# A change to a kernel

A Trainium2 kernel in raw Bass. Each change is traced through the code before it is run; then its result is given, and at the end why.

## The inputs

From the reference program:

~~~python
kernel_name = 'mk_hybrid_d2_jaxref_r8_4de81f'
~~~

The reference program's inputs, by name, type and shape:

~~~text
L0_attn_a_x: float32 [8, 256, 128]
L0_attn_a_W_r: float32 [128, 128]
L0_attn_a_b_r: float32 [128]
L0_attn_a_W_k: float32 [128, 128]
L0_attn_a_b_k: float32 [128]
L0_attn_a_W_v: float32 [128, 128]
L0_attn_a_b_v: float32 [128]
L0_attn_a_W_g: float32 [128, 128]
L0_attn_a_b_g: float32 [128]
L0_attn_a_W_o: float32 [128, 128]
L0_attn_a_b_o: float32 [128]
L0_attn_a_decay: float32 [16, 1, 1]
L0_attn_a_eta: float32 [16, 1, 1]
L0_attn_a_time_mix_r: float32 [1, 1, 128]
L0_attn_a_time_mix_k: float32 [1, 1, 128]
L0_attn_a_time_mix_v: float32 [1, 1, 128]
L0_attn_a_time_mix_g: float32 [1, 1, 128]
L0_attn_a_gn_weight: float32 [128]
L0_attn_a_gn_bias: float32 [128]
L0_attn_b_Wq: float32 [128, 512]
L0_attn_b_bq: float32 [512]
L0_attn_b_Wk: float32 [128, 128]
L0_attn_b_bk: float32 [128]
L0_attn_b_Wv: float32 [128, 512]
L0_attn_b_bv: float32 [512]
L0_attn_b_sink_scalars: float32 [64, 1, 1]
L0_attn_b_v_nulls: float32 [64, 8]
L0_attn_b_Wo: float32 [128, 128]
L0_attn_b_bo: float32 [128]
L0_ffn_Wqkv: float32 [6, 128, 3072]
L0_ffn_q_scale: float32 [6, 64]
L0_ffn_k_scale: float32 [6, 64]
L0_ffn_Wo: float32 [6, 1024, 128]
L0_ffn_ln_g: float32 [6, 128]
L0_ffn_ln_b: float32 [6, 128]
L0_ffn_W1: float32 [6, 128, 682]
L0_ffn_b1: float32 [6, 682]
L0_ffn_W2: float32 [6, 341, 128]
L0_ffn_b2: float32 [6, 128]
L1_attn_a_Wz: float32 [128, 128]
L1_attn_a_bz: float32 [128]
L1_attn_a_Wza: float32 [128, 128]
L1_attn_a_bza: float32 [128]
L1_attn_a_Wy: float32 [128, 128]
L1_attn_a_by: float32 [128]
L1_attn_a_Wya: float32 [128, 128]
L1_attn_a_bya: float32 [128]
L1_attn_a_norm_w: float32 [128]
L1_attn_a_lc_re: float32 [128]
L1_attn_a_lc_im: float32 [128]
L1_attn_b_wq: float32 [128, 128]
L1_attn_b_wk: float32 [128, 128]
L1_attn_b_wv: float32 [128, 128]
L1_attn_b_wo: float32 [128, 128]
L1_ffn_Wq: float32 [128, 128]
L1_ffn_Wk: float32 [128, 128]
L1_ffn_Wv: float32 [128, 128]
L1_ffn_Wo: float32 [128, 128]
L1_ffn_Wff: float32 [128, 128]
~~~

## The kernel

This version passes the check below. Parts that the changes do not touch are left out, as marked.

~~~python
from contextlib import ExitStack
import numpy as np
import concourse.bass as bass
from concourse import mybir
F32 = mybir.dt.float32
ALU = mybir.AluOpType
ACT = mybir.ActivationFunctionType
AX_X = mybir.AxisListType.X
ds = bass.ds
P = 128
B, T, C = 8, 256, 128
N = B * T
CH = 512
NCH = N // CH
DEPTH, FH, FD = 6, 16, 64
WIN = 32
# ... lines 17 to 19 left out
DIM = [min(P, DI - P * m) for m in range(-(-DI // P))]
UNITS_IN_BODY = 2
TILES = 2 * UNITS_IN_BODY
# ... lines 23 to 25 left out
def nth(turn, per_turn, j):
    return turn * per_turn + j + 1
def rotary_constants():
    half = np.arange(0, FD, 2, dtype=np.float32)
# ... lines 30 to 35 left out
    scale = base[None, :] ** power[:, None]
    scale = np.concatenate([scale, scale], -1)
# ... lines 38 to 82 left out
def program(nc, d, out, parts=ALL):
    ctx = ExitStack()
    with ctx:
        def sem(name):
            return ctx.enter_context(nc.semaphore(name))
        def sb(name, cols):
            return ctx.enter_context(nc.sbuf_tensor(name, [P, cols], F32))
# ... lines 90 to 94 left out
            def take(self, cols):
                got = arena[:, self.at:self.at + cols]
                self.at += cols
                assert self.at <= arena_cols, self.at
                return got
        XO = sb("XO", N)
        XN = sb("XN", N)
        ident = sb("ident", P)
        mean_w = sb("mean_w", P)
        eps = sb("eps", 4)
        PS = ctx.enter_context(nc.psum_tensor("PS", [P, 8, CH], F32))
# ... lines 106 to 108 left out
        XT = ffn.take(N)
# ... lines 110 to 127 left out
        KT = [attn.take(PAIRS * (WIN + T)).rearrange("p (m t) -> p m t", m=PAIRS) for _ in range(UNITS_IN_BODY)]
# ... lines 129 to 194 left out
        def wait_alone(eng, semaphore, count):
            if not isinstance(count, int):
                count = eng.compute_val(count)
            eng.wait_ge(phase_end, 0)
            eng.wait_ge(semaphore, count)
# ... lines 200 to 306 left out
            def scores(g, tt, s):
                uu, par = divmod(tt, 2)
                if s == 0:
                    wait_alone(pe, turned_copied, nth(g, TURN_PER, place_qk(tt, 3)) + 2)
                wait_alone(pe, scores_read, nth(g, SCORE_PER, 2 * tt + s))
                for m in range(PAIRS):
                    for w in range(4):
                        at = par * P + w * WIN
                        last = pe.matmul(PS[w * WIN:(w + 1) * WIN, SCORE + s, m * FD:(m + 1) * FD],
                                         qT[s * FD:(s + 1) * FD, m, w * WIN:(w + 1) * WIN],
                                         KT[uu % 2][s * FD:(s + 1) * FD, m, at:at + 2 * WIN],
                                         start=True, stop=True)
                last.then_inc(scores_ready, 1)
# ... lines 320 to 334 left out
            def heads(g, tt, final):
                par = tt % 2
                pe.wait_ge(turned_copied, nth(g, TURN_PER, place_probs(tt, 3 + par, final)) + 2)
                for j in range(2):
                    n = head_index(tt, j)
                    pe.wait_ge(o_copied, nth(g, HEAD_PER, n))
                    for m in range(4):
                        for s in range(2):
                            slot = s * PAIRS + 4 * j + m
                            h = 2 * (4 * j + m) + s
                            rows = slice(s * FD, (s + 1) * FD)
                            last = pe.matmul(PS[rows, HEAD + n % 2, m * P:(m + 1) * P],
                                             V[tt][:, h * FD:(h + 1) * FD], PT[:, slot, :],
                                             start=True, stop=True)
                            if par == 1:
                                last = pe.matmul(PS[rows, HEAD + n % 2, m * P:m * P + WIN],
                                                 V[tt - 1][:, h * FD:(h + 1) * FD], PTv[:, slot, :],
                                                 start=False, stop=True, skip_group_check=True)
                    last.then_inc(o_ready, 1)
# ... lines 354 to 389 left out
        def fa_scalar(act, run):
            def enter(unit, uu):
                act.activation(xs[uu][0:64, :], XT[0:64, ds(unit * T, T)], ACT.Copy)
                act.activation(xs[uu][64:128, 1:T], XT[64:128, ds(unit * T, T - 1)], ACT.Copy).then_inc(xs_ready, 1)
# ... lines 394 to 413 left out
            def copy_turned(g, tt):
                uu, par = divmod(tt, 2)
                for c in range(4):
# ... lines 417 to 419 left out
                    to = qT[:, m, :] if c < 2 else KT[uu % 2][:, m, WIN + par * P:WIN + (par + 1) * P]
# ... lines 421 to 437 left out
            def copy_heads(g, tt, j):
                uu, par = divmod(tt, 2)
# ... lines 440 to 449 left out
            def body(g, it, final):
                for tt in range(TILES):
                    further = not (final and tt + 2 >= TILES)
# ... lines 453 to 480 left out
        def fa_vector(dve, run):
# ... lines 482 to 524 left out
            def add_stream(g, it, uu):
                at = ds((it * UNITS_IN_BODY + uu) * T, T)
# ... lines 527 to 549 left out
        def fa_gpsimd(pool, run):
# ... lines 551 to 556 left out
            def rotate(g, tt, qk_turned):
                par = tt % 2
                for k in range(2):
                    part = slice(k * INNER, (k + 1) * INNER)
                    heads = lambda a: a[:, part].rearrange("p (h e) -> p h e", e=FD)
# ... lines 562 to 585 left out
        def ff_shift_scalar(act, run):
            for c in range(NCH):
                to = XN[64:128, c * CH:(c + 1) * CH].rearrange("p (b t) -> p b t", t=T)
                fr = XT[64:128, c * CH:(c + 1) * CH].rearrange("p (b t) -> p b t", t=T)
# ... lines 590 to 619 left out
        def ff_scalar(act, run, n):
# ... lines 621 to 623 left out
            for c in range(NCH):
                for m in range(M):
                    act.wait_ge(up_ready, nth(run, 2 * M * NCH, 2 * (M * c + m)))
                    act.activation(gl[0:DIM[m], c % 2, m, :], PS[0:DIM[m], 2 * m, :], ACT.Gelu,
                                   bias=fvec[0:DIM[m], 3 + m:4 + m]).then_inc(gelu_ready, 1)
# ... lines 629 to 779 left out
        def a0_vector(dve, n0):
# ... lines 781 to 852 left out
            for c in range(4):
                dve.tensor_tensor(
# ... lines 855 to 857 left out
                    .broadcast_to([P, part, HD8, HD8]), ALU.mult).then_inc(s_stat, 1)
# ... lines 859 to 884 left out
        def a0_scalar(act, n0):
# ... lines 886 to 891 left out
            act.activation(a0_head[:, 2:4], a0_head[:, 0:2], ACT.Sigmoid).then_inc(s_unit, 1)
            for k in range(4):
                for c in range(NCH):
                    act.wait_ge(s_proj, k * NCH + c + 1)
                    bank = PS[:, (k % 2) * 4 + c, :]
                    to = chunk(a0_out[:, k * N:(k + 1) * N], c) if k < 3 else chunk(a0_G, c)
                    act.activation(to, bank, ACT.Sigmoid if k in (0, 3) else ACT.Identity,
                                   bias=a0_vec[:, 4 + k:5 + k]).then_inc(s_act, 1)
            log_exp_tables(act)
            act.wait_ge(s_n2, 3)
            act.activation(a0_rn, a0_rn, ACT.Ln, scale=float(2 ** 24)).then_inc(s_rn, 1)
            act.wait_ge(s_rn, 1)
            act.activation(a0_rn, a0_rn, ACT.Exp, bias=eps[:, 1:2], scale=-0.5).then_inc(s_rn, 1)
            act.wait_ge(s_unit, 5)
            with act.Fori(0, T // STEPS) as turn:
                for q in range(STEPS):
                    g = turn * STEPS + q
                    n = turn * STEPS * 4 + 4 * q + 4
                    act.wait_ge(scan_step, turn * STEPS * 6 + 6 * q + 6)
# ... lines 911 to 914 left out
                    act.activation(a0_small[:, 1:2], a0_small[:, 0:1], ACT.Ln, bias=eps[:, 3:4],
                                   scale=1.0 / MAX_NORM2).then_inc(scan_norm, 1)
# ... lines 917 to 919 left out
                    act.activation(a0_F[:, ds(g + 1, 1)], a0_small[:, 2:3], ACT.Exp, scale=-0.5).then_inc(scan_norm, 1)
            act.wait_ge(s_stat, 9)
            act.activation(a0_small[:, 42:43], a0_small[:, 41:42], ACT.Ln, bias=eps[:, 0:1]).then_inc(s_rstd, 1)
            act.wait_ge(s_rstd, 1)
            act.activation(a0_small[:, 43:44], a0_small[:, 42:43], ACT.Exp, scale=-0.5).then_inc(s_rstd, 1)
# ... lines 925 to 988 left out
        def a1_scalar(act, n0):
# ... lines 990 to 998 left out
            for c in range(NCH):
# ... lines 1000 to 1003 left out
                act.activation(chunk(a1_S, c), PS[:, 4 + c, :], ACT.Ln, bias=eps[:, 2:3]).then_inc(a1_log, 1)
                act.wait_ge(a1_log, c + 1)
                act.activation(chunk(a1_S, c), chunk(a1_S, c), ACT.Exp, scale=-0.5).then_inc(a1_rms, 1)
# ... lines 1007 to 1056 left out
        GROUPS, HEADS_IN_GROUP, GROUP = 4, 4, 32
# ... lines 1058 to 1066 left out
        VGROUP = HEADS_IN_GROUP * 40
# ... lines 1068 to 1097 left out
        def mix_sync(sp):
            for k, name in enumerate(("Wq", "Wk", "Wv", "Wo", "Wff")):
                sp.dma_start(hd_w[k], d[f"L1_ffn_{name}"]).then_inc(hd_loaded, 16)
            sp.dma_start(hd_only, d["c_only"]).then_inc(hd_loaded, 16)
# ... lines 1102 to 1109 left out
        def mix_tensor(pe, run, call, n0):
            ln_tensor(pe, n0, XO)
            wait_alone(pe, hd_loaded, 16 * 6 * (run + 1))
            def batch(g, final):
                def scores(u):
                    if u >= 2:
                        wait_alone(pe, hd_exp, nth(g, PAIRS8, u - 2))
                    for s in range(2):
                        grp, v = divmod(2 * u + s, HEADS_IN_GROUP)
                        rows = slice(grp * GROUP, (grp + 1) * GROUP)
                        for t in range(2):
                            last = pe.matmul(PS[:, (u % 2) * 2 + s, t * T:(t + 1) * T],
                                             hd_m[v][rows, t * P:(t + 1) * P], hd_q[rows, :], start=True, stop=True)
                    last.then_inc(hd_scores, 1)
                def heads(u):
                    pe.wait_ge(hd_v_ready, nth(g, PAIRS8, u))
                    for s in range(2):
                        grp, v = divmod(2 * u + s, HEADS_IN_GROUP)
                        at = grp * VGROUP + v * GROUP
                        for t in range(2):
                            last = pe.matmul(PS[grp * GROUP:(grp + 1) * GROUP, 4, 0:T], hd_vm[:, t, at:at + GROUP],
                                             hd_e[u % 2][:, s, t, :], start=(v == 0 and t == 0),
                                             stop=(v == HEADS_IN_GROUP - 1 and t == 1), skip_group_check=True)
                    last.then_inc(hd_out, 1)
                wait_alone(pe, hd_masked, (g + 1) * HEADS_IN_GROUP)
                wait_alone(pe, hd_projected, (g + 1) * 3)
                scores(0)
                scores(1)
                for u in range(PAIRS8):
                    if u + 2 < PAIRS8:
                        scores(u + 2)
                    heads(u)
                    if u == PAIRS8 - 3 and not final:
                        project_tensor(pe, g + 1)
# ... lines 1144 to 1158 left out
        def project_scalar(act, g, b):
            act.wait_ge(hd_proj, g * 2)
            act.activation(hd_x, XN[:, ds(b * T, T)], ACT.Copy).then_inc(hd_entered, 1)
        def mix_scalar(act, run, call, n0):
# ... lines 1163 to 1174 left out
            def batch(g, b, final):
                if not final:
                    project_scalar(act, g + 1, b + 1)
                for u in range(PAIRS8):
                    act.wait_ge(hd_bias, nth(g, PAIRS8, u))
                    if u >= 2:
                        act.wait_ge(hd_out, nth(g, PAIRS8, u - 2))
                    for s in range(2):
                        for t in range(2):
                            st = hd_st[u % 2]
                            last = act.activation(hd_e[u % 2][:, s, t, :], PS[:, (u % 2) * 2 + s, t * T:(t + 1) * T],
                                                  ACT.Exp, bias=st[:, 4 + 2 * s + t:5 + 2 * s + t], scale=MIX_SCALE,
                                                  accum_out=st[:, 8 + 2 * s + t:9 + 2 * s + t])
                    last.then_inc(hd_exp, 1)
                if not final:
                    copy_projected(g + 1)
                act.wait_ge(hd_out, (g + 1) * PAIRS8)
                act.activation(hd_Z[:, ds(b * T, T)], PS[:, 4, 0:T], ACT.Copy).then_inc(hd_copied, 1)
# ... lines 1193 to 1197 left out
            for k in range(2):
# ... lines 1199 to 1202 left out
                for c in range(NCH):
                    act.wait_ge(tail_floor, nth(n, NCH, c))
                    act.activation(chunk(hd_rn, c), chunk(hd_rn, c), ACT.Ln, scale=float(C * 2 ** 24)).then_inc(tail_log, 1)
# ... lines 1206 to 1216 left out
        def mix_vector(dve, run, call, n0):
# ... lines 1218 to 1221 left out
            def batch(g, final):
                def shift(u):
                    st = hd_st[u % 2]
                    dve.wait_ge(hd_scores, nth(g, PAIRS8, u))
                    dve.tensor_reduce(st[:, 0:4], PS[:, (u % 2) * 2:(u % 2) * 2 + 2, :]
                                      .rearrange("p h (t q) -> p (h t) q", t=2), AX_X, ALU.max).then_inc(hd_max, 1)
                    dve.wait_ge(hd_max, nth(g, PAIRS8, u))
                    dve.tensor_scalar(st[:, 4:8], st[:, 0:4], -MIX_SCALE, None, ALU.mult).then_inc(hd_bias, 1)
                def values(u):
# ... lines 1231 to 1238 left out
                    at = grp * VGROUP + v * 40
                    to = hd_vm[:, :, at:at + 80].rearrange("p t (h x) -> p t h x", h=2)[:, :, :, 0:8]
                    fr = hd_v[:, :, u * 16:(u + 1) * 16].rearrange("p t (h x) -> p t h x", h=2)
                    rc = st[:, 12:16].rearrange("p (h t o) -> p t h o", h=2, o=1).broadcast_to([P, 2, 2, 8])
                    dve.tensor_tensor(to, fr, rc, ALU.mult).then_inc(hd_v_ready, 1)
# ... lines 1244 to 1281 left out
        def b1_sync(sp):
            for k, name in enumerate(("wq", "wk", "wv", "wo")):
                sp.dma_start(hd_w[k], d[f"b1_{name}"]).then_inc(hd_loaded, 16)
            sp.dma_start(hd_only, d["c_only"]).then_inc(hd_loaded, 16)
            sp.dma_start(b1_mask, d["c_causal"]).then_inc(hd_loaded, 16)
        def b1_tensor(pe, run, n0):
# ... lines 1288 to 1294 left out
            def batch(g, b, final):
                def scores(u):
                    if u >= 2:
                        wait_alone(pe, b1_added, nth(b, 2 * PAIRS8, 2 * (u - 2) + 1))
                    for s in range(2):
                        grp, v = divmod(2 * u + s, HEADS_IN_GROUP)
                        rows = slice(grp * GROUP, (grp + 1) * GROUP)
                        bank = (u % 2) * 2 + s
                        pe.matmul(PS[:, bank, 0:P], hd_m[v][rows, 0:P], b1_ks[rows, 0:P], start=True, stop=True)
                        last = pe.matmul(PS[:, bank, P:BLOCKS], hd_m[v][rows, P:T], b1_ks[rows, P:BLOCKS],
                                         start=True, stop=True)
                    last.then_inc(hd_scores, 1)
                def turn(u):
                    if u >= 1:
                        pe.wait_ge(b1_copied, nth(b, PAIRS8, u - 1))
                    pe.wait_ge(b1_probs, nth(b, PAIRS8, u))
                    for s in range(2):
                        for k, at in enumerate((0, 2, 1)):
                            last = pe.transpose(PS[:, 4 + s, at * P:(at + 1) * P],
                                                b1_e[u % 2][:, s, k * P:(k + 1) * P], ident[:])
                    last.then_inc(b1_turned, 1)
                def heads(u):
                    pe.wait_ge(b1_copied, nth(b, PAIRS8, u))
                    if u == 0:
                        pe.wait_ge(hd_v_ready, (g + 1) * PAIRS8)
                    for s in range(2):
                        grp, v = divmod(2 * u + s, HEADS_IN_GROUP)
                        rows = slice(grp * GROUP, (grp + 1) * GROUP)
                        at = grp * VGROUP + v * GROUP
                        turned_probs = b1_t[u % 2][:, s, :]
                        pe.matmul(PS[rows, 6, 0:T], hd_vm[:, 0, at:at + GROUP], turned_probs[:, 0:T],
                                  start=(v == 0), stop=False, skip_group_check=True)
                        last = pe.matmul(PS[rows, 6, P:T], hd_vm[:, 1, at:at + GROUP], turned_probs[:, T:BLOCKS],
                                         start=False, stop=(v == HEADS_IN_GROUP - 1), skip_group_check=True)
                    last.then_inc(hd_out, 1)
# ... lines 1330 to 1352 left out
        def b1_scalar(act, run, n0):
            ln_scalar(act, n0)
            wait_alone(act, ln_scaled, (n0 + 1) * NCH)
            def enter(g, b):
                act.wait_ge(hd_proj, g * 2)
                act.activation(hd_x, XN[:, ds(b * T, T)], ACT.Copy).then_inc(hd_entered, 1)
# ... lines 1359 to 1365 left out
            def batch(g, b, final):
# ... lines 1367 to 1370 left out
                if not final:
                    enter(g + 1, b + 1)
# ... lines 1373 to 1377 left out
                for u in range(PAIRS8):
# ... lines 1379 to 1381 left out
                    for s in range(2):
                        for t, (lo, hi) in enumerate(ROW_BLOCKS):
                            st = hd_st[u % 2]
                            last = act.activation(b1_e[u % 2][:, s, lo:hi], b1_s[u % 2][:, s, lo:hi], ACT.Exp,
                                                  bias=st[:, 4 + 2 * t + s:5 + 2 * t + s], scale=B1_SCALE,
# ... lines 1387 to 1394 left out
                act.activation(hd_Z[:, ds(b * T, T)], PS[:, 6, 0:T], ACT.Copy).then_inc(hd_copied, 1)
            enter(run * B + 1, 0)
            copy_projected(run * B + 1)
            with act.Fori(0, B - 1) as b:
                batch(run * B + b + 1, b, False)
            batch(run * B + B, B - 1, True)
        def b1_vector(dve, run, n0):
            ln_vector(dve, n0, XO, XN)
# ... lines 1403 to 1410 left out
            def batch(g, b, final):
                dve.wait_ge(hd_projected, g * 3 + 3)
                dve.wait_ge(hd_out, g * PAIRS8)
                for t in range(2):
                    to = hd_vm[:, t, :].rearrange("p (h x) -> p h x", x=40)[:, :, 0:8]
                    last = dve.tensor_copy(to, hd_v[:, t, :].rearrange("p (h x) -> p h x", x=8))
                last.then_inc(hd_v_ready, PAIRS8)
                def shift(u):
                    st, S = hd_st[u % 2], b1_s[u % 2]
# ... lines 1420 to 1423 left out
                    mask = b1_mask.rearrange("p (o j) -> p o j", o=1).broadcast_to([P, 2, 2 * P])
                    dve.tensor_copy(S[:, :, 2 * P:BLOCKS], banks[:, :, 2 * P:BLOCKS]).then_inc(b1_added, 1)
                    dve.tensor_tensor(S[:, :, 0:2 * P], banks[:, :, 0:2 * P], mask, ALU.add).then_inc(b1_added, 1)
                    dve.wait_ge(b1_added, nth(b, 2 * PAIRS8, 2 * u + 1))
                    for t, (lo, hi) in enumerate(ROW_BLOCKS):
                        dve.tensor_reduce(st[:, 2 * t:2 * t + 2], S[:, :, lo:hi], AX_X, ALU.max)\
# ... lines 1430 to 1433 left out
                def normalise(u):
# ... lines 1435 to 1440 left out
                    for s in range(2):
                        for t, (lo, hi) in enumerate(ROW_BLOCKS):
# ... lines 1443 to 1453 left out
            with dve.Fori(0, B - 1) as b:
                batch(run * B + b + 1, b, False)
            batch(run * B + B, B - 1, True)
            for c in range(NCH):
                dve.wait_ge(b1_lin, c + 1)
# ... lines 1459 to 1467 stand in the diff
        b0_wk = b0.take(2 * C)
        b0_wv = b0.take(BR * C)
        b0_wo = b0.take(C)
# ... lines 1471 to 1491 stand in the diff
        CT = XN[:].rearrange("p (t f) -> p t f", f=C)
        b0_loaded = sem("b0_loaded")
        b0_ones = sem("b0_ones")
        b0_tanh = sem("b0_tanh")
        b0_sinks = sem("b0_sinks")
# ... lines 1497 to 1500 left out
        b0_self = sem("b0_self")
        b0_floor = sem("b0_floor")
        b0_log = sem("b0_log")
        b0_rk_ready = sem("b0_rk_ready")
# ... lines 1505 to 1518 stand in the diff
        b0_ct_copied = sem("b0_ct_copied")
        b0_lin = sem("b0_lin")
        b0_x = sem("b0_x")
        PAIRS_QK = BR + 1
# ... lines 1523 to 1535 stand in the diff
            pe.wait_ge(ln_scaled, (n0 + 1) * NCH)
            for c in range(NCH):
                for i in range(ITEMS):
                    n = ITEMS * c + i
                    if n >= 8:
                        pe.wait_ge(b0_freed, n - 7)
                    if i < 2 * PAIRS_QK:
                        w = b0_wq[:, i * C:(i + 1) * C] if i < 2 * BR else b0_wk[:, (i - 2 * BR) * C:(i - 2 * BR + 1) * C]
                        pe.matmul(PS[:, n % 8, :], w, chunk(XN, c), start=True, stop=True).then_inc(b0_proj, 1)
                    else:
                        t = 4 * c + i - 2 * PAIRS_QK
                        pe.matmul(PS[:, n % 8, :], XN[:, t * P:(t + 1) * P], b0_wv, start=True, stop=True)\
                          .then_inc(b0_proj, 1)
            pe.wait_ge(b0_freed, ITEMS * NCH)
            for c in range(NCH):
# ... lines 1551 to 1594 stand in the diff
                last.then_inc(b0_ct_turned, 1)
            for c in range(NCH):
                pe.wait_ge(b0_ct_copied, c + 1)
                pe.matmul(PS[:, 4 + c, :], b0_wo, chunk(b0_ct, c), start=True, stop=True).then_inc(b0_lin, 1)
        def b0_scalar(act, n0):
            ln_scalar(act, n0)
            act.wait_ge(b0_loaded, B0_LOADS)
            act.activation(b0_sink[:, 0:BR * BH], b0_sink[:, 0:BR * BH], ACT.Tanh).then_inc(b0_tanh, 1)
            log_exp_tables(act)
            for c in range(NCH):
                act.wait_ge(b0_roped, PAIRS_QK * (c + 1))
                act.activation(chunk(b0_sq, c), chunk(b0_K, c), ACT.Square).then_inc(b0_ksq, 1)
            for c in range(NCH):
                act.wait_ge(b0_floor, c + 1)
                act.activation(chunk(b0_rk, c), chunk(b0_rk, c), ACT.Ln).then_inc(b0_log, 1)
                act.wait_ge(b0_log, c + 1)
# ... lines 1611 to 1647 stand in the diff
            for c in range(NCH):
                for j in range(PAIRS_QK):
                    n = ITEMS * c + 2 * j
                    to = chunk(b0_Q[:, j, :], c) if j < BR else chunk(b0_K, c)
                    tmp = b0_tmp[:, 0:CH]
                    m = PAIRS_QK * c + j
                    for k, half in enumerate((to, tmp)):
# ... lines 1655 to 1658 left out
                        dve.scalar_tensor_tensor(h3(half), h3(PS[:, (n + k) % 8, :]), b0_vec[:, 2 * j + k:2 * j + k + 1],
                                                 b0_tab[:, k:k + 1, :].broadcast_to([P, CH // T, T]),
                                                 ALU.add, ALU.mult).then_inc(b0_freed, 1)
                    dve.wait_ge(b0_freed, n + 2)
                    dve.tensor_tensor(to, to, tmp, ALU.add).then_inc(b0_roped, 1)
                for j in range(4):
                    n = ITEMS * c + 2 * PAIRS_QK + j
                    dve.wait_ge(b0_proj, n + 1)
                    if n == 2 * PAIRS_QK:
                        dve.wait_ge(b0_ones, 1)
                    dve.tensor_tensor(b0_V[:, 4 * c + j, :, 0:8], PS[:, n % 8, :].rearrange("p (h e) -> p h e", e=8),
# ... lines 1670 to 1672 left out
                dve.tensor_scalar(chunk(b0_rk, c), PS[:, c, :], 1e-6, None, ALU.max).then_inc(b0_floor, 1)
            for c in range(NCH):
                dve.wait_ge(b0_rk_ready, c + 1)
# ... lines 1676 to 1757 stand in the diff
                dve.wait_ge(b0_lin, c + 1)
# ... lines 1759 to 1771 stand in the diff
        block = ctx.enter_context(nc.Block())
        K, n0, run, plan, calls = 1, 0, 0, [], {"ffn": 0, "mix": 0}
        for part in parts:
# ... lines 1775 to 1781 left out
        @block.sync
        def _(sp):
# ... lines 1784 to 1799 left out
        @block.tensor
        def _(pe):
# ... lines 1802 to 1818 left out
            store_tensor(pe)
        @block.scalar
        def _(act):
# ... lines 1822 to 1828 stand in the diff
                                        (hd_exp, PAIRS8), (hd_out, PAIRS8), (hd_copied, 1)):
                act.sem_inc(semaphore, of_batch)
            load_scalar(act)
            meet(act, 1)
# ... lines 1833 to 1845 left out
                    b1_scalar(act, run, n0)
                meet(act, K + 1)
            store_scalar(act)
# ... lines 1849 to 1857 stand in the diff
            for semaphore, of_batch in ((hd_masked, HEADS_IN_GROUP), (hd_max, PAIRS8), (hd_bias, PAIRS8),
                                        (hd_recip, PAIRS8), (hd_v_ready, PAIRS8)):
                dve.sem_inc(semaphore, of_batch)
            dve.sem_inc(stream_added, 1)
# ... lines 1862 to 1877 left out
        @block.gpsimd
        def _(pool):
# ... lines 1880 to 1887 left out
def laid_out(inputs):
# ... lines 1889 to 1895 left out
    for m, rows in enumerate(DIM):
# ... lines 1897 to 1904 left out
    for k, name in enumerate("rkvg"):
# ... lines 1906 to 1913 left out
    for k, name in enumerate(("bza", "bz", "bya", "by", "norm_w", "lc_re", "lc_im")):
# ... lines 1915 to 1929 left out
    d["b0_vectors"] = v
    by_head = lambda m: m.reshape(-1, 4, 16, 8).transpose(0, 2, 1, 3).reshape(-1, 4 * C)
    d["b0_Wv"], d["b0_bv"], d["b0_nulls"] = by_head(a["L0_attn_b_Wv"]), by_head(a["L0_attn_b_bv"]), by_head(a["L0_attn_b_v_nulls"])
    d["b0_sinks"] = a["L0_attn_b_sink_scalars"].reshape(4, 16).T.reshape(1, 64)
# ... lines 1934 to 1946 left out
~~~

## The check

Each version is built for the chip and then run in the instruction-level simulator with its race detector on. The run must end, and the outputs must be finite and agree with the reference within bounds. A version can fail by a data race, a semaphore race, a deadlock, NaN or inf, wrong values, a read of memory that it has not written, or a refusal by the build. The simulator fills memory that was never written with NaN and refuses most reads of bytes that still belong to an earlier tile.

## Change 1, to the kernel above

~~~diff
--- before.py
+++ after.py
@@ -1459,9 +1459,11 @@
                 dve.tensor_tensor(chunk(XO, c), chunk(XO, c), PS[:, c, :], ALU.add)
         BR, BH = 4, 16
         UNITS = BH
-        QUAD = 4
-        QUADS = UNITS // QUAD
-        STAGES = UNITS // 2
+        PAIRS_B0 = UNITS // 2
+        STAGES = UNITS // 4
+        BLOCK_KEYS = ((0, 0), (1, 1), (0, 1))
+        CHUNKS = len(BLOCK_KEYS) * PAIRS_B0
+        VROW = BR * BH * 9
         SIG = float(np.pi / np.sqrt(3.0))
         b0 = Space(0)
         b0_wq = b0.take(2 * BR * C)
@@ -1471,21 +1473,23 @@
         b0_vec = b0.take(16)
         b0_bv = b0.take(BR * C)
         b0_ones8 = b0.take(P)
-        b0_only = b0.take(BH)
+        b0_only = b0.take(4)
         b0_tab = b0.take(2 * T).rearrange("p (k t) -> p k t", k=2)
         b0_tri = b0.take(P)
         b0_sink = b0.take(2 * BR * BH)
         b0_null = b0.take(BR * C)
         b0_Q = b0.take(BR * N).rearrange("p (r t) -> p r t", r=BR)
         b0_K = b0.take(N)
-        b0_V = b0.take(2 * B * BR * BH * 9).rearrange("p (t h e) -> p t h e", h=BR * BH, e=9)
-        b0_KM = [b0.take(T) for _ in range(2 * QUAD)]
-        b0_m = [b0.take(3 * CH) for _ in range(2)]
+        b0_vflat = b0.take(2 * B * VROW)
+        b0_V = b0_vflat.rearrange("p (t h e) -> p t h e", h=BR * BH, e=9)
+        b0_KM = [b0.take(T) for _ in range(2)]
+        b0_qb = [b0.take(BR * T).rearrange("p (r t) -> p r t", r=BR) for _ in range(2)]
+        b0_vb = [b0.take(2 * VROW + 32) for _ in range(2)]
         b0_w = b0.take(8 * 3 * CH).rearrange("p (u j) -> p u j", u=8)
-        b0_sg = [b0.take(3 * CH) for _ in range(2)]
-        b0_den = b0.take(2 * QUAD * BR)
-        b0_ctx = b0.take(2 * QUAD * BR * 8)
-        b0_tmp = b0_sg[0]
+        b0_ho = [b0.take(T) for _ in range(2)]
+        b0_den = b0.take(4 * BR)
+        b0_ctx = b0.take(4 * BR * 8)
+        b0_tmp = b0.take(CH)
         b0_rk = b0_w.rearrange("p u j -> p (u j)")[:, 0:N]
         b0_sq = b0_w.rearrange("p u j -> p (u j)")[:, N:2 * N]
         b0_ct = b0_Q.rearrange("p r t -> p (r t)")[:, 0:N]
@@ -1505,14 +1509,15 @@
         b0_kn = sem("b0_kn")
         b0_km = sem("b0_km")
         b0_scores = sem("b0_scores")
-        b0_min = sem("b0_min")
+        b0_entered = sem("b0_entered")
         b0_e = sem("b0_e")
         b0_l = sem("b0_l")
         b0_soft = sem("b0_soft")
-        b0_sigm = sem("b0_sigm")
+        b0_weight = sem("b0_weight")
         b0_masked = sem("b0_masked")
-        b0_weight = sem("b0_weight")
         b0_out = sem("b0_out")
+        b0_evac = sem("b0_evac")
+        b0_turned = sem("b0_turned")
         b0_ctx_step = sem("b0_ctx_step")
         b0_done = sem("b0_done")
         b0_ct_turned = sem("b0_ct_turned")
@@ -1523,13 +1528,17 @@
         ITEMS = 2 * PAIRS_QK + 4
         def b0_sync(sp):
             loads = [(b0_wq, "b0_Wq"), (b0_wk, "b0_Wk"), (b0_wv, "b0_Wv"), (b0_wo, "L0_attn_b_Wo"),
-                     (b0_vec, "b0_vectors"), (b0_ones8, "c_ones8"), (b0_only, "c_only16"), (b0_tri, "c_tri"),
+                     (b0_vec, "b0_vectors"), (b0_ones8, "c_ones8"), (b0_only, "c_only"), (b0_tri, "c_tri"),
                      (b0_tab.rearrange("p k t -> p (k t)"), "c_rope")]
             for to, name in loads:
                 sp.dma_start(to, d[name]).then_inc(b0_loaded, 16)
             for to, name in ((b0_bv, "b0_bv"), (b0_sink[:, 0:BR * BH], "b0_sinks"), (b0_null, "b0_nulls")):
                 sp.dma_start(to, d[name].broadcast_to([P, to.shape[1]])).then_inc(b0_loaded, 16)
         B0_LOADS = 16 * 12
+        def b0_chunk(p, k):
+            return b0_w[:, 2 * (p % 4):2 * (p % 4) + 2, k * CH:(k + 1) * CH]
+        def head_of_unit(u):
+            return 8 * (u // 2 % 2) + 4 * (u % 2) + u // 4
         def b0_tensor(pe, n0):
             ln_tensor(pe, n0, XO)
             pe.wait_ge(b0_loaded, B0_LOADS)
@@ -1551,44 +1560,67 @@
                 pe.wait_ge(b0_ksq, c + 1)
                 pe.matmul(PS[:, c, :], b0_ones8, chunk(b0_sq, c), start=True, stop=True).then_inc(b0_self, 1)
             wait_alone(pe, b0_kn, NCH)
-            def scores(b, u):
-                if u % QUAD == 0:
-                    wait_alone(pe, b0_km, nth(b, QUADS, u // QUAD))
-                at = b * T + (u // UNITS) * T
-                wait_alone(pe, b0_soft, nth(b, UNITS, u - 2) + 2)
-                for k, (kt, qt) in enumerate(((0, 0), (1, 1), (0, 1))):
-                    last = pe.matmul(PS[:, (u % 2) * 3 + k, :], b0_KM[u % (2 * QUAD)][:, kt * P:(kt + 1) * P],
-                                     b0_Q[:, :, ds(at + qt * P, P)], start=True, stop=True)
+            def scores(b, par, i):
+                p, k = divmod(i, 3)
+                n = p // 2
+                rows_of = lambda s: slice((2 * (p % 2) + s) * 32, (2 * (p % 2) + s + 1) * 32)
+                if i % CHUNKS == 0:
+                    wait_alone(pe, b0_entered, nth(b, 2, 2 * (i // CHUNKS) + 1))
+                if i % 6 == 0:
+                    wait_alone(pe, b0_km, nth(b, STAGES, n))
+                wait_alone(pe, b0_soft, nth(b, CHUNKS, i - 3) + 3)
+                kt, qt = BLOCK_KEYS[k]
+                for s in range(2):
+                    last = pe.matmul(PS[:, 2 * k + s, :], b0_KM[n % 2][rows_of(s), kt * P:(kt + 1) * P],
+                                     b0_qb[(par + i // CHUNKS) % 2][rows_of(s), :, qt * P:(qt + 1) * P],
+                                     start=True, stop=True)
                 last.then_inc(b0_scores, 1)
-            def heads(b, u):
-                quad, v = divmod(u, QUAD)
-                if v == 0:
-                    wait_alone(pe, b0_done, nth(b, QUADS, quad - 2) + 2)
-                pe.wait_ge(b0_weight, nth(b, UNITS, u) + 2)
-                w = b0_w[:, u % 8, :]
+            def heads(b, par, u):
+                h0 = head_of_unit(u) * BR
+                half = (u % 2) * T
+                pe.wait_ge(b0_masked, nth(b, UNITS, u))
+                pe.wait_ge(b0_evac, nth(b, UNITS, u - 2) + 2)
+                w = b0_w[:, u % 8, :].rearrange("p (k r j) -> p k r j", k=3, r=BR)
+                value = lambda kt, r: b0_vb[par][:, kt * VROW + (h0 + r) * 9:kt * VROW + (h0 + r) * 9 + 32]
                 for r in range(BR):
-                    h = u * BR + r
-                    block = lambda k: w[:, k * CH + r * P:k * CH + (r + 1) * P]
-                    o = lambda qt: PS[:, 6 + quad % 2, ((qt * QUAD + v) * BR + r) * 9:
-                                      ((qt * QUAD + v) * BR + r) * 9 + 9]
-                    value = lambda kt: b0_V[:, ds(b * 2 + kt, 1), h, :].rearrange("p o e -> p (o e)")
-                    pe.matmul(o(0), block(0), value(0), start=True, stop=True)
-                    pe.matmul(o(1), block(2), value(0), start=True, stop=False)
-                    last = pe.matmul(o(1), block(1), value(1), start=False, stop=True)
+                    pe.matmul(PS[r * 32:(r + 1) * 32, 6, half:half + T], value(0, r), w[:, 0:3:2, r, :],
+                              start=True, stop=False, skip_group_check=True)
+                for r in range(BR):
+                    last = pe.matmul(PS[r * 32:(r + 1) * 32, 6, half + P:half + T], value(1, r), w[:, 1, r, :],
+                                     start=False, stop=True, skip_group_check=True)
                 last.then_inc(b0_out, 1)
-            def batch(b, final):
+            def turn(b, u):
+                pe.wait_ge(b0_evac, nth(b, UNITS, u) + 2)
+                if u % 2 == 0:
+                    pe.wait_ge(b0_done, nth(b, PAIRS_B0, u // 2 - 1) + 1)
+                for qt in range(2):
+                    at = (u % 2) * T + qt * P
+                    last = pe.transpose(PS[:, 7, at:at + P], b0_ho[u % 2][:, qt * P:(qt + 1) * P], ident[:])
+                last.then_inc(b0_turned, 1)
+            def stage(b, par, n, final):
+                ahead = lambda *chunks: [scores(b, par, 6 * (n + 1) + c) for c in chunks if not (final and n + 1 == STAGES)]
+                further = lambda *chunks: [scores(b, par, 6 * (n + 2) + c) for c in chunks if not (final and n + 2 >= STAGES)]
+                heads(b, par, 4 * n)
+                ahead(3)
+                heads(b, par, 4 * n + 1)
+                turn(b, 4 * n)
+                ahead(4, 5)
+                heads(b, par, 4 * n + 2)
+                turn(b, 4 * n + 1)
+                heads(b, par, 4 * n + 3)
+                turn(b, 4 * n + 2)
+                turn(b, 4 * n + 3)
+                further(0, 1, 2)
+            for i in range(9):
+                scores(0, 0, i)
+            with pe.Fori(0, B // 2 - 1) as it:
+                for par in range(2):
+                    for n in range(STAGES):
+                        stage(it * 2 + par, par, n, False)
+            for par in range(2):
                 for n in range(STAGES):
-                    if not (final and n + 2 >= STAGES):
-                        scores(b, 2 * n + 4)
-                        scores(b, 2 * n + 5)
-                    heads(b, 2 * n)
-                    heads(b, 2 * n + 1)
-            for u in range(4):
-                scores(0, u)
-            with pe.Fori(0, B - 1) as b:
-                batch(b, False)
-            batch(B - 1, True)
-            pe.wait_ge(b0_done, QUADS * B + 2)
+                    stage(B - 2 + par, par, n, par == 1)
+            pe.wait_ge(b0_done, PAIRS_B0 * B + 1)
             for c in range(NCH):
                 for j in range(4):
                     last = pe.transpose(PS[:, c, j * P:(j + 1) * P], CT[:, 4 * c + j, :], ident[:])
@@ -1611,37 +1643,33 @@
                 act.activation(chunk(b0_rk, c), chunk(b0_rk, c), ACT.Exp, scale=-0.5).then_inc(b0_rk_ready, 1)
             def soft(b, n):
                 log_exp_tables(act)
-                for u in (2 * n, 2 * n + 1):
-                    act.wait_ge(b0_min, nth(b, UNITS, u))
-                    act.activation(b0_m[u % 2], b0_m[u % 2], ACT.Exp).then_inc(b0_e, 1)
-                    act.wait_ge(b0_e, nth(b, UNITS, u))
-                    act.activation(b0_m[u % 2], b0_m[u % 2], ACT.Ln, bias=1.0).then_inc(b0_l, 1)
-            def sigmoid(b, n):
-                for u in (2 * n, 2 * n + 1):
-                    act.wait_ge(b0_soft, nth(b, UNITS, u) + 2)
-                    act.wait_ge(b0_weight, nth(b, UNITS, u - 2) + 2)
-                    act.activation(b0_sg[u % 2], b0_w[:, u % 8, :], ACT.Sigmoid, scale=SIG).then_inc(b0_sigm, 1)
-            def batch(b, final):
+                for i in range(6 * n, 6 * n + 6):
+                    p, k = divmod(i, 3)
+                    act.wait_ge(b0_scores, nth(b, CHUNKS, i))
+                    if k == 0:
+                        act.wait_ge(b0_out, nth(b, UNITS, 2 * p + 1 - 8) + 8)
+                    w = b0_chunk(p, k)
+                    act.activation(w, PS[:, 2 * k:2 * k + 2, :], ACT.Exp).then_inc(b0_e, 1)
+                    act.wait_ge(b0_e, nth(b, CHUNKS, i))
+                    act.activation(w, w, ACT.Ln, bias=1.0).then_inc(b0_l, 1)
+            def weigh(b, n):
+                for p in (2 * n, 2 * n + 1):
+                    both = b0_w[:, 2 * (p % 4):2 * (p % 4) + 2, :]
+                    act.wait_ge(b0_soft, nth(b, CHUNKS, 3 * p + 2) + 3)
+                    act.activation(both, both, ACT.Silu, scale=SIG).then_inc(b0_weight, 1)
+            with act.Fori(0, B) as b:
                 for n in range(STAGES):
-                    if not (final and n + 1 >= STAGES):
-                        sigmoid(b, n + 1)
-                    if not (final and n + 2 >= STAGES):
-                        soft(b, n + 2)
-            soft(0, 0)
-            sigmoid(0, 0)
-            soft(0, 1)
-            with act.Fori(0, B - 1) as b:
-                batch(b, False)
-            batch(B - 1, True)
+                    soft(b, n)
+                    weigh(b, n)
             for c in range(NCH):
                 act.wait_ge(b0_ct_turned, c + 1)
                 act.activation(chunk(b0_ct, c), PS[:, c, :], ACT.Copy).then_inc(b0_ct_copied, 1)
         def b0_vector(dve, n0):
             ln_vector(dve, n0, XO, XN)
             dve.wait_ge(b0_tanh, 1)
-            dve.tensor_scalar(b0_sink[:, 0:BR * BH], b0_sink[:, 0:BR * BH], 1e-6, None, ALU.add).then_inc(b0_sinks, 1)
+            dve.tensor_scalar(b0_sink[:, 0:BR * BH], b0_sink[:, 0:BR * BH], 1e-6, SIG, ALU.add, ALU.mult).then_inc(b0_sinks, 1)
             dve.wait_ge(b0_sinks, 1)
-            dve.tensor_scalar(b0_sink[:, BR * BH:], b0_sink[:, 0:BR * BH], 1e-6, None, ALU.add).then_inc(b0_sinks, 1)
+            dve.tensor_scalar(b0_sink[:, BR * BH:], b0_sink[:, 0:BR * BH], 1e-6 * SIG, None, ALU.add).then_inc(b0_sinks, 1)
             null3 = b0_null.rearrange("p (h e) -> p h e", e=8)
             sink3 = b0_sink[:, 0:BR * BH].rearrange("p (h o) -> p h o", o=1)
             dve.tensor_tensor(null3, null3, sink3.broadcast_to([P, BR * BH, 8]), ALU.mult).then_inc(b0_sinks, 1)
@@ -1676,82 +1704,85 @@
                 dve.scalar_tensor_tensor(chunk(b0_K, c), chunk(b0_K, c), float(8 ** -0.5), chunk(b0_rk, c),
                                          ALU.mult, ALU.mult).then_inc(b0_kn, 1)
             wait_alone(dve, b0_kn, NCH)
-            def masked_keys(b, quad):
-                at = b * T + (quad // QUADS) * T
-                dve.wait_ge(b0_scores, nth(b, UNITS, (quad - 1) * QUAD - 1) + UNITS)
-                for v in range(QUAD):
-                    u = quad * QUAD + v
-                    last = dve.tensor_scalar(b0_KM[u % (2 * QUAD)], b0_K[:, ds(at, T)],
-                                             b0_only[:, u % UNITS:u % UNITS + 1], None, ALU.mult)
-                last.then_inc(b0_km, 1)
-            def clamp(b, u):
-                S = PS[:, (u % 2) * 3:(u % 2) * 3 + 3, :].rearrange("p k j -> p (k j)")
-                dve.wait_ge(b0_scores, nth(b, UNITS, u) + UNITS)
-                dve.wait_ge(b0_soft, nth(b, UNITS, u - 2) + 2)
-                dve.tensor_scalar(b0_m[u % 2], S, 40.0, None, ALU.min).then_inc(b0_min, 1)
-            def larger(b, u):
-                S = PS[:, (u % 2) * 3:(u % 2) * 3 + 3, :].rearrange("p k j -> p (k j)")
-                dve.wait_ge(b0_l, nth(b, UNITS, u))
-                dve.wait_ge(b0_out, nth(b, UNITS, u - 8) + 8)
-                dve.tensor_tensor(b0_w[:, u % 8, :], b0_m[u % 2], S, ALU.max).then_inc(b0_soft, 1)
-            def weigh(b, u):
-                w = b0_w[:, u % 8, :]
-                dve.wait_ge(b0_masked, nth(b, UNITS, u))
-                dve.tensor_tensor(w, w, b0_sg[u % 2], ALU.mult).then_inc(b0_weight, 1)
-            def context(b, quad):
-                step = nth(b, 5 * QUADS, 5 * quad)
-                dve.wait_ge(b0_out, nth(b, UNITS, quad * QUAD + QUAD - 1) + 8)
-                O = PS[:, 6 + quad % 2, 0:2 * QUAD * BR * 9].rearrange("p (q h e) -> p q h e", q=2, e=9)
-                HB = QUAD * BR
-                heads_of = slice(quad * HB, (quad + 1) * HB)
-                den = b0_den.rearrange("p (q h) -> p q h", q=2)
-                sinks = b0_sink[:, BR * BH:][:, heads_of].rearrange("p (o h) -> p o h", o=1).broadcast_to([P, 2, HB])
-                dve.tensor_tensor(den, O[:, :, :, 8:9].rearrange("p q h o -> p q (h o)"), sinks, ALU.add)\
-                   .then_inc(b0_ctx_step, 1)
-                nulls = b0_null[:, quad * HB * 8:(quad + 1) * HB * 8]
-                X = b0_ctx.rearrange("p (q h e) -> p q h e", q=2, e=8)
+            def enter(b, par):
+                dve.tensor_copy(b0_qb[par], b0_Q[:, :, ds(b * T, T)]).then_inc(b0_entered, 1)
+                dve.tensor_copy(b0_vb[par][:, 0:2 * VROW], b0_vflat[:, ds(b * 2 * VROW, 2 * VROW)]).then_inc(b0_entered, 1)
+            def masked_keys(b, n):
+                at = (b + n // STAGES) * T
+                v = n % STAGES
+                dve.tensor_scalar(b0_KM[n % 2], b0_K[:, ds(at, T)], b0_only[:, v:v + 1], None, ALU.mult)\
+                   .then_inc(b0_km, 1)
+            def larger(b, i):
+                p, k = divmod(i, 3)
+                w = b0_chunk(p, k)
+                dve.wait_ge(b0_l, nth(b, CHUNKS, i))
+                dve.scalar_tensor_tensor(w, w, 44.0, PS[:, 2 * k:2 * k + 2, :], ALU.min, ALU.max).then_inc(b0_soft, 1)
+            def evacuate(b, u):
+                dve.wait_ge(b0_out, nth(b, UNITS, u) + 8)
+                dve.wait_ge(b0_turned, nth(b, UNITS, u - 2) + 2)
+                half = (u % 2) * T
+                dve.tensor_copy(b0_ho[u % 2], PS[:, 6, half:half + T]).then_inc(b0_evac, 1)
+            sink4 = b0_sink[:, BR * BH:].rearrange("p (g v r) -> p g v r", g=4, v=4)
+            null4 = b0_null.rearrange("p (g v r e) -> p g v r e", g=4, v=4, r=BR)
+            CT5 = XN[:].rearrange("p (t g v e) -> p t g v e", g=4, v=4, e=8)
+            def context(b, p):
+                step = nth(b, 6 * PAIRS_B0, 6 * p)
+                g2, v = 2 * (p % 2), p // 2
+                dve.wait_ge(b0_turned, nth(b, UNITS, 2 * p + 1) + 2)
+                O = PS[:, 7, :].rearrange("p (s q r x) -> p s q r x", s=2, q=2, x=32)
+                den = b0_den.rearrange("p (s q r) -> p s q r", s=2, q=2)
+                X = b0_ctx.rearrange("p (s q r e) -> p s q r e", s=2, q=2, e=8)
                 for q in range(2):
-                    dve.tensor_tensor(X[:, q, :, :], O[:, q, :, 0:8], nulls.rearrange("p (h e) -> p h e", e=8), ALU.add)\
+                    dve.tensor_tensor(den[:, :, q, :], O[:, :, q, :, 8:9].rearrange("p s r o -> p s (r o)"),
+                                      sink4[:, g2:g2 + 2, v, :], ALU.add).then_inc(b0_ctx_step, 1)
+                for q in range(2):
+                    dve.tensor_tensor(X[:, :, q, :, :], O[:, :, q, :, 0:8], null4[:, g2:g2 + 2, v, :, :], ALU.add)\
                        .then_inc(b0_ctx_step, 1)
-                dve.wait_ge(b0_ctx_step, step)
+                dve.wait_ge(b0_ctx_step, step + 1)
                 dve.reciprocal(b0_den, b0_den).then_inc(b0_ctx_step, 1)
-                dve.wait_ge(b0_ctx_step, step + 3)
+                dve.wait_ge(b0_ctx_step, step + 4)
                 X2 = b0_ctx.rearrange("p (h e) -> p h e", e=8)
-                alpha = b0_den.rearrange("p (h o) -> p h o", o=1).broadcast_to([P, 2 * HB, 8])
+                alpha = b0_den.rearrange("p (h o) -> p h o", o=1).broadcast_to([P, 4 * BR, 8])
                 dve.tensor_tensor(X2, X2, alpha, ALU.mult).then_inc(b0_ctx_step, 1)
-                dve.wait_ge(b0_ctx_step, step + 4)
+                dve.wait_ge(b0_ctx_step, step + 5)
                 for q in range(2):
-                    to = CT[:, ds(b * 2 + q, 1), quad * 32:(quad + 1) * 32].rearrange("p o f -> p (o f)")
-                    fr = b0_ctx[:, q * HB * 8:(q + 1) * HB * 8].rearrange("p (h r e) -> p h e r", r=BR, e=8)
-                    last = dve.tensor_reduce(to.rearrange("p (h e) -> p h e", e=8), fr, AX_X, ALU.add)
+                    to = CT5[:, ds(b * 2 + q, 1), g2:g2 + 2, v, :].rearrange("p o s e -> p (o s) e")
+                    last = dve.tensor_reduce(to, X[:, :, q, :, :].rearrange("p s r e -> p s e r"), AX_X, ALU.add)
                 last.then_inc(b0_done, 1)
-            def stage(b, n, ahead, keys=None, done=None):
-                weigh(b, 2 * n)
-                weigh(b, 2 * n + 1)
-                if keys is not None:
-                    masked_keys(b, keys)
-                if done is not None:
-                    context(b, done)
-                if ahead:
-                    clamp(b, 2 * n + 4)
-                    clamp(b, 2 * n + 5)
-                    larger(b, 2 * n + 4)
-                    larger(b, 2 * n + 5)
-            def batch(b, final):
-                for n in range(1, STAGES if final else STAGES + 1):
-                    stage(b, n, not (final and n + 2 >= STAGES), (n + 3) // 2 if n % 2 == 1 and not (final and n + 3 >= STAGES) else None,
-                          n // 2 - 1 if n % 2 == 0 else None)
-                if final:
-                    context(b, QUADS - 1)
+            def stage(b, par, n, final):
+                more = not (final and n + 1 == STAGES)
+                for c in range(2 if more else 0):
+                    larger(b, 6 * (n + 1) + c)
+                evacuate(b, 4 * n)
+                for c in range(2, 3 if more else 2):
+                    larger(b, 6 * (n + 1) + c)
+                evacuate(b, 4 * n + 1)
+                for c in range(3, 4 if more else 3):
+                    larger(b, 6 * (n + 1) + c)
+                context(b, 2 * n)
+                for c in range(4, 6 if more else 4):
+                    larger(b, 6 * (n + 1) + c)
+                evacuate(b, 4 * n + 2)
+                evacuate(b, 4 * n + 3)
+                context(b, 2 * n + 1)
+                if not (final and n + 2 >= STAGES):
+                    dve.wait_ge(b0_scores, nth(b, CHUNKS, 6 * n + 5))
+                    masked_keys(b, n + 2)
+                if n == STAGES - 1 and final is False:
+                    enter(b + 2, par)
+            enter(0, 0)
+            enter(1, 1)
             masked_keys(0, 0)
-            for u in range(4):
-                clamp(0, u)
-                larger(0, u)
             masked_keys(0, 1)
-            stage(0, 0, True)
-            with dve.Fori(0, B - 1) as b:
-                batch(b, False)
-            batch(B - 1, True)
+            for i in range(6):
+                larger(0, i)
+            with dve.Fori(0, B // 2 - 1) as it:
+                for par in range(2):
+                    for n in range(STAGES):
+                        stage(it * 2 + par, par, n, False)
+            for par in range(2):
+                for n in range(STAGES):
+                    stage(B - 2 + par, par, n, None if par == 0 else True)
             for c in range(NCH):
                 dve.tensor_scalar(chunk(XO, c), chunk(XO, c), b0_vec[:, 10:11], None, ALU.add).then_inc(b0_x, 1)
             for c in range(NCH):
@@ -1759,13 +1790,15 @@
                 dve.wait_ge(b0_x, c + 1)
                 dve.scalar_tensor_tensor(chunk(XO, c), PS[:, 4 + c, :], 1.0 / BR, chunk(XO, c), ALU.mult, ALU.add)
         def b0_gpsimd(pool):
-            pool.memset(b0_V, 1.0).then_inc(b0_ones, 1)
+            for vb in b0_vb:
+                pool.memset(vb[:, 2 * VROW:], 0.0)
+            pool.memset(b0_vflat, 1.0).then_inc(b0_ones, 1)
             wait_alone(pool, b0_loaded, B0_LOADS)
             def mask(b, u):
-                wait_alone(pool, b0_sigm, nth(b, UNITS, u))
-                s3 = b0_sg[u % 2][:, 0:2 * CH].rearrange("p (r j) -> p r j", j=P)
+                wait_alone(pool, b0_weight, nth(b, PAIRS_B0, u // 2))
+                w3 = b0_w[:, u % 8, 0:2 * CH].rearrange("p (r j) -> p r j", j=P)
                 tri = b0_tri.rearrange("p (o j) -> p o j", o=1).broadcast_to([P, 2 * BR, P])
-                pool.tensor_tensor(s3, s3, tri, ALU.mult).then_inc(b0_masked, 1)
+                pool.tensor_tensor(w3, w3, tri, ALU.mult).then_inc(b0_masked, 1)
             with pool.Fori(0, B) as b:
                 for u in range(UNITS):
                     mask(b, u)
@@ -1822,7 +1855,6 @@
             act.sem_inc(qkv_copied, 2)
             act.sem_inc(turned_copied, 2)
             act.sem_inc(o_copied, 2)
-            act.sem_inc(b0_scores, UNITS)
             act.sem_inc(b0_out, 8)
             act.sem_inc(scan_norm, 4)
             for semaphore, of_batch in ((hd_entered, 1), (hd_proj, 2), (hd_projected, 3), (hd_scores, PAIRS8),
@@ -1849,9 +1881,10 @@
         @block.vector
         def _(dve):
             dve.sem_inc(scores_read, 2)
-            dve.sem_inc(b0_soft, 2)
-            dve.sem_inc(b0_weight, 2)
-            dve.sem_inc(b0_done, 2)
+            dve.sem_inc(b0_soft, 3)
+            dve.sem_inc(b0_evac, 2)
+            dve.sem_inc(b0_turned, 2)
+            dve.sem_inc(b0_done, 1)
             dve.sem_inc(t1_ready, 3)
             dve.sem_inc(t2_ready, 3)
             dve.sem_inc(norm2_own, 1)
~~~

### Trace

1. Hunks in order.
- Constants: PAIRS_B0=8, STAGES=4, CHUNKS=24, VROW=576.
- Arena: `b0_only` shrinks to 4 columns; `b0_vflat`, `b0_qb`, `b0_vb`, `b0_ho` are added; `b0_m` and `b0_sg` are removed; `b0_tmp` gets its own bytes.
- Semaphores: `b0_min` and `b0_sigm` leave; `b0_entered`, `b0_evac`, `b0_turned` arrive.
- Loads: `c_only` replaces `c_only16`.
- Tensor: scores go to banks 0-5, heads to bank 6, transposes to bank 7.
- Scalar: Exp, Ln, then Silu, in place in `b0_w`.
- Vector: sinks are scaled by SIG; `enter`, `larger`, `evacuate`, `context` are new or rewritten.
- Gpsimd: pads of `b0_vb` are zeroed, and the mask acts on `b0_w`.
- Initial increments: soft 3, evac 2, turned 2, done 1; those of scores and weight are gone.

2. Space. The old takes sum to 44096 columns and the new ones to 41700, so the arena shrinks. The widest value slice starts at 576+63*9=1143 and ends at 1175, inside 2*576+32=1184. The pad beyond 1152 is written by `pool.memset(vb[:, 2 * VROW:], 0.0)` before the memset carrying `b0_ones`. Each Pool core runs its own share in order, and DVE waits on `b0_ones` before any V write, so the pads precede PE's reads. Whether LN scratch shares those arena bytes is in left-out lines.

3. Is the head mapping right? `rows_of(s)` picks group 2*(p%2)+s, and `b0_only` column v=n%4 keeps eight rows of each 32-row group, if `c_only` has the four-column form that `hd_only` implies; its builder is left out. The head is then 4*group+v. `head_of_unit(u)` gives 8*(p%2)+4*(u%2)+u//4, which is the same. u=5: p=2, group 1, v=1, head 5; the formula gives 0+4+1=5. `context` uses g2=2*(p%2), v=p//2, with s selecting the group, and agrees.

4. Arithmetic. Silu with scale SIG gives SIG*w*sigmoid(SIG*w). Sinks become (tanh+1e-6)*SIG, their second half adds 1e-6*SIG, and nulls are multiplied by the scaled sink, so numerator and denominator share one factor. The removed clamp at 40 is replaced by `w, w, 44.0, PS..., ALU.min, ALU.max`. Exp overflows only for a score above about 88; the size of the scores is not printed, but keys are normalised, so this is unlikely.

5. Scores. Prologue chunks 0-8: chunk 3 waits soft nth(0,24,0)+3=4, which is the initial 3 plus one `larger`. The prologue of DVE does `larger` 0-5, which frees chunks up to 8. Chunk 6 waits km 2, met by the two starting `masked_keys`. Chunk 24 of b waits entered 2b+4, met by `enter(b+1)`. Each chunk's two row tiles write different banks, 2k and 2k+1, and a later row tile reuses a bank only after its soft wait.

6. Does the order of stage 0 lock? PE: heads 0, scores 9 (soft 6), heads 1, turn 0, scores 10 and 11 (soft 7, 8), heads 2, turn 1, heads 3, turn 2, turn 3, scores 12-14. DVE: larger 6, 7, evacuate 0, larger 8, evacuate 1, larger 9, context 0, larger 10, 11, evacuate 2, 3, context 1, masked keys 2. Context 0 needs turn 1, which needs evac 1 and soft 8, both earlier on DVE. Turn 2 needs done of pair 0 and evac 2. Scores 12 needs km 3, after context 1, after turn 3. No cycle is found.

7. Last trips. Vector and tensor loops cover b=0..5, then 6 and 7. `enter(b+2)` runs only for `final is False`, filling 2..7. For par 0 at the end final is None, so `more` is true and batch 7 is still fed. For par 1 the tails are dropped on both engines. b0_done ends at 1+64=65, matching `PAIRS_B0 * B + 1`.

8. Reuse of `b0_w` and of the batch copies. Exp of pair 4 waits `b0_out` nth(0,16,1)+8=10, so units 0 and 1 are consumed. `enter(b+2, par)` follows context 7, which follows turn 15 and therefore heads 15, so `b0_vb[par]` and `b0_qb[par]` are free. DVE's read of `b0_vflat` follows its own writes past `wait_alone(dve, b0_kn, NCH)`.

9. `context` counters: two den increments, two X, one reciprocal, one multiply, so six per pair. The waits step+1, step+4, step+5 are 2, 5, 6 of the pair. Bank 7: an even turn waits for the previous pair's done, and context reads after the odd turn, so PE and DVE never share bank 7.

10. Accumulation in bank 6. Branch r sits in quadrant r; its start matmul over `half:half + T` clears the quadrant's bits in the bank, then the k=1 matmul adds on `half + P:half + T`. No other start in that quadrant falls between them, and the other half's group is already complete, so the sums hold.

11. Does anything keep PE and DVE apart in bank 6? `heads(u)` writes half u%2 of bank 6 on all four quadrants after `pe.wait_ge(b0_evac, nth(b, UNITS, u - 2) + 2)`. `evacuate(u-1)` reads the other half of bank 6 with `dve.tensor_copy(b0_ho[u % 2], PS[:, 6, half:half + T])`. Take u=1, b=0: the wait is 0-1+1+2=2, which the initial increments alone meet. Between heads 0 and heads 1 PE waits only for soft of chunk 6 in scores 9, and `larger(6)` precedes `evacuate(0)` on DVE. The masked wait for unit 1 leads back through weight 0 to early chunks. So heads 1 and evacuate 0 are unordered.

12. The same at u=3: heads 3 waits evac 4, that is unit 1 evacuated, and turn 1 before it needs the same; evacuate 2 is not awaited. For u=2, heads 2 follows turn 0 and needs only evac 0, so evacuate 1 may still be reading. The Trainium skill's PSUM page says that a TensorE write and a VectorE read in one bank and quadrant collide even on disjoint columns, and that the hardware does not arbitrate. Distinct halves protect the bytes but not the bank. The double buffer needed two banks, or a wait for unit u-1.

13. Can timing hide it? Both become ready from the same event at u=3: heads 2 releases evacuate 2 through `b0_out`, while PE runs turn 1 and goes on to heads 3. Each stage repeats this over 8 batches, so an overlap is likely to occur.

14. Weighing. Counts, head mapping, reuse and lifetimes close on the printed lines. The open fault is bank 6 shared by heads(u) and evacuate(u-1) with no ordering wait. The doubt is whether the check judges banks or only bytes; bytes alone are ordered. The forecast is a PSUM bank conflict, reported as a data race.

Verdict before the run: it fails with a data race (chance of passing: 42 in 100).

### Result

The version failed with a data race.

~~~text
PsumBankConflict: PSUM bank conflict (core 0): DVE READ(PS) and the earlier PE WRITE(PS) both use PSUM bank 6, partitions 0-31, and nothing orders them: the earlier instruction is PE instruction #15201 and engine DVE is only synchronized with PE instructions through #15194.
Prior Instruction I-2591 :  PE Matmult out=[dt.float32@PS_set+3456:[[4096, 32], [1, 128]]] in=[dt.float32@arena_set+30292:[[44400, 128], [1, 128]], dt.float32@arena_set+26596:[[44400, 128], [1, 32]]] start_tensor_calc=False stop_tensor_calc=True tile_size=(128, 32) tile_position=(0, 0) 
Current Instruction I-11630 : DVE TensorCopy wait:S[b0_turned]>=R[DVE_tmp_11627] out=[dt.float32@arena_set+40532:[[44400, 128], [1, 256]]] in=[dt.float32@PS_set+3072:[[4096, 128], [1, 256]]]  update:S[b0_evac]++1
~~~

## Trying a fix

Step 11 found this fault. PE's unordered write at PS+3456 is the `half + P` matmul of an odd unit in bank 6; DVE's `evacuate` reads the even half at PS+3072. `heads(u)` must wait for evacuation of unit u-1, whichever half it fills, since bank 7 is taken.

~~~diff
--- before.py
+++ after.py
@@ -1580,5 +1580,5 @@
                 half = (u % 2) * T
                 pe.wait_ge(b0_masked, nth(b, UNITS, u))
-                pe.wait_ge(b0_evac, nth(b, UNITS, u - 2) + 2)
+                pe.wait_ge(b0_evac, nth(b, UNITS, u - 1) + 2)
                 w = b0_w[:, u % 8, :].rearrange("p (k r j) -> p k r j", k=3, r=BR)
                 value = lambda kt, r: b0_vb[par][:, kt * VROW + (h0 + r) * 9:kt * VROW + (h0 + r) * 9 + 32]
~~~

Unit 0 still starts on the initial 2, and each later `heads(u)` now follows `evacuate(u - 1)`. The new risk is a deadlock, tightest at `heads(4n+3)`: `evacuate(4n+2)` stands behind `context(2n)`, which needs `turn(4n+1)`, and behind `larger` of chunks 4 and 5; PE issues all of those earlier. Bank 7 is already ordered through `b0_done`. Wrong values from later phases or left-out lines remain the main doubt. Chance of passing: 85 in 100.

The patched version passed the check.

The run confirms that `nth(b, UNITS, u - 1) + 2` cures the fault without a deadlock or wrong values; the patched version was not run on a chip. It gives up the overlap of `heads(u)` with `evacuate(u - 1)`, as two units share bank 6. "PE issues all of those earlier" is false as written: `context` and `larger` run on DVE, and what PE issues earlier is `turn(4n+1)` and the scores of chunks 4 and 5 that they wait for.

## Why change 1 failed

The deciding rule is the message's bank test. The Trainium skill's PSUM page says that a TensorE write and a VectorE read on one bank and quadrant collide even at disjoint columns, with wrong data and status 1004, so an overlap harms a chip too (not run). The earlier passing kernel alternated banks through `6 + quad % 2` and waited on `b0_done` of quad - 2.

The trace in hindsight. The trace's forecast was right, and step 11 decided it. Step 13 is false where it says "Both become ready from the same event at u=3": on DVE `evacuate(b, 4 * n + 2)` stands behind `context(b, 2 * n)`, which waits for turn 1, so heads 2 alone does not release it; heads 3 and evacuate 2 stay unordered all the same. The result settles step 14's doubt: the checker judges banks, not only bytes. Step 2 is false where it says "so the arena shrinks": the message's operands step 44400 columns per partition, above both of its sums, and no hunk changes the arena's size, so only the part that b0 takes shrinks. Step 2 left the LN scratch and step 3 the `c_only` builder to left-out lines. The pass of the patched version shows no further fault behind them in the check.

To carry over. When a change double-buffers column halves of one PSUM bank, in the same quadrants, between two engines, check that each engine's access to one half is ordered against the other engine's access to the other half too, because the hazard is per bank and quadrant, not per column.
